# A change to a kernel

A Trainium2 kernel in raw Bass. Each change is traced through the code before it is run; then its result is given, and at the end why.

## The inputs

From the reference program:

~~~python
kernel_name = 'mk_seq_preln_d2_jaxref_r8_7814f9'
~~~

The reference program's inputs, by name, type and shape:

~~~text
L0_attn_x: float32 [8, 512, 128]
L0_attn_w: float32 [384, 128]
L0_attn_w_out: float32 [128, 128]
L0_ffn_router_w: float32 [8, 128]
L0_ffn_w1: float32 [8, 128, 512]
L0_ffn_b1: float32 [8, 512]
L0_ffn_w2: float32 [8, 512, 128]
L0_ffn_b2: float32 [8, 128]
L1_attn_w_attn: float32 [128, 144]
L1_attn_w_proj: float32 [128, 128]
L1_ffn_w_freq_real: float32 [128, 128]
L1_ffn_w_freq_imag: float32 [128, 128]
L1_ffn_bias: float32 [128]
~~~

## The kernel

This version passes the check below. Parts that the changes do not touch are left out, as marked.

~~~python
from contextlib import ExitStack
import concourse.bass as bass
from concourse import mybir
F32 = mybir.dt.float32
BF16 = mybir.dt.bfloat16
U32 = mybir.dt.uint32
I32 = mybir.dt.int32
ALU = mybir.AluOpType
ACT = mybir.ActivationFunctionType
AX = mybir.AxisListType
P = 128
HEADS = 16
# ... lines 13 to 15 left out
class Signal:
    START = 1
    def __init__(self, sem, per, step=1):
        self.sem, self.per, self.step = sem, per, step
    def at(self, turn, nth):
        return turn * (self.per * self.step) + (nth * self.step + self.START)
    def total(self, raised):
        return raised + self.START
def build(nc, x_in, w_qkv, w_out, router_w, w1, b1, w2, b2, w_attn, w_proj, wf_re, wf_im, f_bias,
          consts, out, layout):
    B, T, D = x_in.shape
    E, _, H = w1.shape
    NT = T // P
    L = D // HEADS
    CAP = max(1, int(T * 2.0 / E) + 1)
    HC = H // P
    SCALE = float(L) ** -0.5
    BE = B * E
# ... lines 34 to 37 left out
    with ExitStack() as ctx:
        def sb(name, shape, dt=F32):
            return ctx.enter_context(nc.sbuf_tensor(name, shape, dt))
        made = []
        def signal(name, per=1, step=1):
            made.append(Signal(ctx.enter_context(nc.semaphore(name)), per, step))
            return made[-1]
        def psum(name, banks):
            return ctx.enter_context(nc.psum_tensor(name, [P, 512 * banks], F32))
        bank = {i: psum(f"bank{i}", 1) for i in (0, 1, 2, 7)}
        wide, wide2 = psum("wide", 2), psum("wide2", 2)
        bank[5], bank[6] = wide2[:, 0:512], wide2[:, 512:1024]
        x_sb = sb("x_sb", [P, B, NT, D])
# ... lines 51 to 54 left out
        ident, tri, ones = const("ident"), const("tri"), const("ones")
        dft_c, dft_s, dft_ns = const("dft_c"), const("dft_s"), const("dft_ns")
        blockdiag, seqmask = const("blockdiag"), const("seqmask")
# ... lines 58 to 62 left out
        w1_sb = sb("w1_sb", [P, E, H])
        w2_sb = sb("w2_sb", [P, E, HC, D])
        b1_raw = sb("b1_raw", [E * HC, P])
        b1T = sb("b1T", [P, E * HC])
        b2rep = sb("b2rep", [P, D])
# ... lines 68 to 74 left out
        rest_l = sb("rest_l", [P, T])
        st6 = sb("st6", [P, 2, NT, 6])
        mvt = sb("mvt", [P, 2, NT, 2])
        mv = sb("mv", [P, B, NT, 2])
        sd = sb("sd", [P, B, NT])
        rstd = sb("rstd", [P, B, NT])
        xln = sb("xln", [P, NT, D])
        xT = sb("xT", [P, T])
        passed = signal("waits_passed")
        def waits_end(engine):
            engine.sem_inc(passed.sem, 1)
        stage = [ExitStack()]
        def new_stage():
            stage[0].close()
# ... lines 89 to 95 stand in the diff
        NW = 9
        NWE = 2 + B
        s_prep_t = signal("prep_transposed")
# ... lines 99 to 119 stand in the diff
                 w2.rearrange("e (c p) d -> p (e c) d", p=P)),
            ):
                sp.dma_start(dst, src).then_inc(s_we.sem, 16)
            for b in range(B):
                sp.dma_start(b2rep[BE + b * E:BE + (b + 1) * E, :], b2).then_inc(s_we.sem, 16)
        def prep_act(q):
            for dst, src in (
# ... lines 127 to 133 left out
                (wp_sb[:, :], w_proj),
                (fb_sb[:, :], f_bias.rearrange("(a d) -> a d", a=1).broadcast_to([P, D])),
# ... lines 136 to 142 stand in the diff
                nc.tensor.transpose(bank[0][:, g * D:(g + 1) * D], wq_raw[:, g, :], ident)
            nc.tensor.transpose(bank[1][:, 0:E], r_raw[:, :], ident[0:E, 0:E])
            nc.tensor.transpose(bank[1][:, 64:64 + E * HC], b1_raw[:, :], ident[0:E * HC, 0:E * HC])
# ... lines 146 to 153 left out
        def prep_dve(dve):
            dve.wait_ge(s_c.sem, s_c.total(16))
            nc.vector.tensor_copy(ident_bf[:, :], ident).then_inc(s_idb.sem, 1)
            dve.wait_ge(s_prep_t.sem, s_prep_t.total(1))
            nc.vector.tensor_copy(wqT[:, :], bank[0][:, 0:3 * D]).then_inc(s_prep_v.sem, 1)
            nc.vector.tensor_copy(rT[:, :], bank[1][:, 0:E]).then_inc(s_prep_v.sem, 1)
            nc.vector.tensor_copy(b1T[:, :], bank[1][:, 64:64 + E * HC]).then_inc(s_prep_v.sem, 1)
            nc.vector.tensor_copy(a12[:, :, :].rearrange("p a d -> p (a d)"),
# ... lines 162 to 181 stand in the diff
                waits_end(dve)
                for r in range(n):
                    for k in range(NT):
                        ins = nc.vector.bn_aggr(mvt[:, r, k, :], st6[:, r, k, :])
# ... lines 186 to 211 stand in the diff
        a_qmax, a_qc, a_qe, a_qsum = A("q_max"), A("q_shifted"), A("q_exp"), A("q_sum")
        a_kn, a_den, a_rden, a_qs = A("k_norm_psum"), A("denominator"), A("denominator_inverse"), A("q_soft")
        a_kv, a_cum, a_prod, a_red = A("outer", NT), A("outer_sums_psum", NT), A("q_times_sums", NT), A("y_intra", NT)
# ... lines 215 to 221 stand in the diff
        qmax = scratch("qmax", [P, NT * HEADS])
        q_sh = scratch("q_sh", [P, NT, D])
# ... lines 224 to 240 left out
        def dve_lin_qsum(dve, b):
            dve.wait_ge(a_qe.sem, a_qe.at(b, 1))
            dve.wait_ge(a_den.sem, a_den.at(b, 0))
            nc.vector.tensor_reduce(qsum[:, :], by_head(qe[:, :, :]), AX.X, ALU.add).then_inc(a_qsum.sem, 1)
        def dve_lin_den(dve, b):
# ... lines 246 to 248 left out
            nc.vector.tensor_tensor(by_head(den[:, :, :]), psN[:, :].rearrange("p (kh l) -> p kh l", l=L),
                                    qsum[:, :].unsqueeze(2).broadcast_to([P, NT * HEADS, L]),
                                    ALU.mult).then_inc(a_den.sem, 1)
# ... lines 252 to 256 left out
        def dve_lin_prod(dve, b, k):
# ... lines 258 to 260 left out
            nc.vector.tensor_tensor(
                prod[:, k % 2, :].rearrange("p (hl m) -> p hl m", m=L),
                wide[:, :].rearrange("p (hl m) -> p hl m", m=L),
                qs[:, k, :].unsqueeze(2).broadcast_to([P, D, L]), ALU.mult).then_inc(a_prod.sem, 1)
        def dve_lin_reduce(dve, b, k):
# ... lines 266 to 268 left out
            nc.vector.tensor_reduce(
                y_in[:, k, :].rearrange("p (h m) -> p h m", m=L),
                prod[:, k % 2, :].rearrange("p (h l m) -> p h m l", l=L, m=L), AX.X, ALU.add).then_inc(a_red.sem, 1)
        def dve_lin_state(dve, b):
            dve.wait_ge(a_stp.sem, a_stp.at(b, 1))
            dve.wait_ge(a_yTp.sem, a_yTp.at(b, 0))
            nc.vector.tensor_tensor(state[:, :, :], psS[:, 0:(NT - 1) * D].rearrange("p (k d) -> p k d", d=D),
                                    blockdiag.unsqueeze(1).broadcast_to([P, NT - 1, D]), ALU.mult).then_inc(a_st.sem, 1)
        def dve_lin_residual(dve, b):
            dve.wait_ge(a_o.sem, a_o.at(b, 1))
            nc.vector.tensor_tensor(x_sb[:, b, :, :], x_sb[:, b, :, :],
                                    psN[:, :].rearrange("p (k d) -> p k d", d=D), ALU.add).then_inc(a_x.sem, 1)
        def dve_lin_stats(dve, b):
            dve.wait_ge(a_x.sem, a_x.at(b, 1))
# ... lines 283 to 324 left out
        def act_lin_kx_qv(act, b, par, k, first=False):
# ... lines 326 to 386 left out
        def pool_lin_outer(pool, b, par, k, first=False):
# ... lines 388 to 418 left out
        def pe_lin_xT(pe, b, first=False):
# ... lines 420 to 433 left out
        def pe_lin_key_sums(pe, b, par, first=False):
            pe.wait_ge(a_kxe.sem, a_kxe.at(b, 1))
            if not first:
                pe.wait_ge(a_x.sem, a_x.at(b - 1, 0))
# ... lines 438 to 477 left out
        def pe_lin_project(pe, b, last=False):
# ... lines 479 to 505 left out
        def lin_pe(pe):
# ... lines 507 to 518 left out
            pe_lin_project(pe, B - 1, last=True)
        R = lambda name, per=1, step=1: signal("route_" + name, per, step)
        r_xln, r_xTp, r_xT, r_lgp, r_lg = R("xln", NT), R("xT_psum"), R("xT"), R("logits_psum"), R("logits")
        r_soft, r_exp = R("softmax_steps"), R("exp")
# ... lines 523 to 529 stand in the diff
        TOP = P // 8
        new_stage()
        lg = scratch("lg", [P, NT, B, E])
        rmax = scratch("rmax", [P, NT * B])
        sc = scratch("sc", [P, NT, B, E])
        scT = scratch("scT", [BE, T])
        work = scratch("work", [BE, T])
        slot_v = scratch("slot_v", [BE, P + 8])
        slot_t = scratch("slot_t", [BE, P + 8], U32)
# ... lines 539 to 545 stand in the diff
        rx = scratch("rx", [P, B, NT, D])
        rxT = scratch("rxT", [P, 2, T])
        psRT, psLG = (bank[0], bank[2]), (bank[1], bank[7])
        seq_base = const("seq_base")
        xln_dram = nc.dram_tensor("xln_dram", (B * T, D), F32, kind="Internal").ap()
        x_dram = nc.dram_tensor("x_dram", (B * T, D), F32, kind="Internal").ap()
        def of_sequence(dram, b):
            return dram[b * T:(b + 1) * T, :].rearrange("(k p) d -> p k d", p=P)
        def route_dve(dve):
            for b in range(B):
                for k in range(NT):
                    nc.vector.tensor_scalar(rx[:, b, k, :], x_sb[:, b, k, :], mv[:, b, k, 0:1],
                                            rstd[:, b, k:k + 1], ALU.subtract, ALU.mult).then_inc(r_xln.sem, 1)
# ... lines 559 to 565 left out
            nc.vector.tensor_reduce(rmax[:, :], rows(lg), AX.X, ALU.add).then_inc(r_soft.sem, 1)
# ... lines 567 to 569 left out
            nc.vector.tensor_tensor(rows(sc), rows(lg), spread, ALU.mult).then_inc(r_soft.sem, 1)
            dve.wait_ge(r_scTp.sem, r_scTp.total(1))
            nc.vector.tensor_copy(work[:, :], bank[0][0:BE, :]).then_inc(r_scT.sem, 1)
            nc.vector.tensor_copy(scT[:, :], bank[0][0:BE, :]).then_inc(r_scT.sem, 1)
            dve.wait_ge(r_scT.sem, r_scT.total(2))
            for n in range(TOP + 1):
                eight = slice(8 * n, 8 * n + 8)
                if n:
                    dve.wait_ge(r_rep.sem, r_rep.total(n))
                nc.vector.max(slot_v[:, eight], work[:, :]).then_inc(r_top.sem, 1)
                dve.wait_ge(r_top.sem, r_top.total(n + 1))
                nc.vector.max_index(slot_t[:, eight], slot_v[:, eight], work[:, :]).then_inc(r_at.sem, 1)
                if n < TOP:
# ... lines 583 to 601 stand in the diff
        def route_pool(pool):
            pool.wait_ge(a_x.sem, a_x.total(B))
            nc.gpsimd.iota(tokens[:, :], [[1, T]], base=0, channel_multiplier=0).then_inc(r_tok.sem, 1)
# ... lines 605 to 607 left out
        def act_route_logits(act, b, par):
            act.wait_ge(r_lgp.sem, r_lgp.at(b, 1))
            nc.scalar.activation(lg[:, :, b, :], psLG[par][:, 0:NT * E].rearrange("p (k e) -> p k e", e=E),
# ... lines 611 to 637 left out
        def route_pe(pe):
# ... lines 639 to 645 left out
            for k in range(NT):
                ins = nc.tensor.transpose(bank[0][0:BE, k * P:(k + 1) * P],
                                          sc[:, k, :, :].rearrange("p b e -> p (b e)"), ident)
# ... lines 649 to 673 stand in the diff
        hl = scratch("hl", [P, E, HC, B])
        ylT = scratch("ylT", [P, B, E])
        rest_r = scratch("rest_r", [P, B, D])
        x_row = scratch("x_row", [P, 2, B, D])
# ... lines 678 to 690 stand in the diff
            nc.gpsimd.indirect_dma_start(
                out=x_row[:, e % 2, b, :], out_offset=None, in_=xln_dram,
                in_offset=bass.IndirectOffsetOnAxis(ap=row_u[:, b * E + e:b * E + e + 1], axis=0)).then_inc(m_g[e % 2][b // G], 16)
        def pool_moe_scatter(pool, e, b):
            if e:
                pool.wait_ge(m_sc[b], 16 * e)
            nc.gpsimd.indirect_dma_start(
                out=x_dram, out_offset=bass.IndirectOffsetOnAxis(ap=row_u[:, b * E + e:b * E + e + 1], axis=0),
# ... lines 699 to 710 stand in the diff
                        pool.wait_ge(m_xgp, 2 * e)
# ... lines 712 to 721 stand in the diff
            nc.vector.tensor_copy(xgT[:, half, :], psX[half][:, :]).then_inc(m_xg, 1)
        def dve_moe_gated(dve, e, half):
# ... lines 724 to 777 stand in the diff
                pe.wait_ge(m_xg, 2 * (e - 1) + half + 1)
# ... lines 779 to 846 stand in the diff
                pe_moe_output(pe, e, 1, range(0, 2))
# ... lines 848 to 853 stand in the diff
        q_kpart, q_qpart, q_v, q_kx, q_qx = Q("k_parts", 5), Q("q_parts", 5), Q("v"), Q("k_slots", PARTS), Q("q_slots", NT * (PARTS - 1))
# ... lines 855 to 860 left out
        NM = len(max_units)
# ... lines 862 to 895 left out
        MAX_STEPS = range(2, 14)
        max_in, at_unit = {}, 0
        for s in MAX_STEPS:
            count = -(-(NM - at_unit) // (MAX_STEPS[-1] + 1 - s))
# ... lines 900 to 925 left out
        def split(dve, sig, b, whole, rest, parts, ops=range(2 * PARTS - 1)):
            for n in ops:
# ... lines 928 to 930 left out
                if n % 2 == 0:
                    nc.vector.tensor_copy(part, whole if n == 0 else rest).then_inc(sig.sem, 1)
                else:
                    nc.vector.tensor_tensor(rest, whole if n == 1 else rest, part, ALU.subtract).then_inc(sig.sem, 1)
# ... lines 935 to 980 left out
        def dve_divide(dve, b, tiles):
            for k in tiles:
# ... lines 983 to 987 left out
                nc.vector.tensor_tensor(y2[:, k, :].rearrange("p (h l) -> p h l", l=L), ps[:, :, 0:L],
                                        rd[:, k % 2, :].unsqueeze(2).broadcast_to([P, HEADS, L]),
                                        ALU.mult).then_inc(q_y.sem, 1)
        def dve_residual(dve, b):
            dve.wait_ge(q_prp.sem, q_prp.at(b, 1))
            nc.vector.tensor_tensor(x_sb[:, b], x_sb[:, b], psM2[1][:, :].rearrange("p (k d) -> p k d", d=D),
                                    ALU.add).then_inc(q_x.sem, 1)
# ... lines 995 to 1025 left out
        def mqa_dve(dve):
# ... lines 1027 to 1029 left out
            nc.vector.tensor_copy(kTe[64:P, :, :], shift_rows[64:P, :].unsqueeze(2).broadcast_to([64, 2, T])).then_inc(q_init.sem, 1)
# ... lines 1031 to 1073 left out
        def pool_turn(pool, b, middle=True, front=True):
            for s in range(STEPS):
                pool_causal(pool, b, 2 * s)
                pool_causal(pool, b, 2 * s + 1)
                if middle and slots_ahead + s < NSLOT:
                    pool_slots(pool, b + 1, slots_ahead + s)
# ... lines 1080 to 1087 stand in the diff
                pool_slots(pool, 1, m)
            pool_turn(pool, 0)
            pool_turn(pool, 1)
            with nc.gpsimd.Fori(1, B // 2 - 1) as i:
# ... lines 1092 to 1190 left out
        def pe_xT(pe, b, first=False):
# ... lines 1192 to 1209 left out
        def pe_kT(pe, b, first=False):
# ... lines 1211 to 1229 left out
        def pe_max(pe, b, par, units, places, first=False, front=True):
            for n in units:
                k, h, nh = max_units[n]
                pe.wait_ge(q_qT.sem, q_qT.at(b, 2 * k + 2))
                place, before = places[n]
# ... lines 1235 to 1339 left out
        def mqa_pe(pe):
# ... lines 1341 to 1348 left out
            for u in range(2 * NT):
# ... lines 1350 to 1352 left out
                elif u % 2 and u > 1:
                    pe_max(pe, 0, 0, [n for n in range(NM) if max_units[n][0] == u // 2 - 1],
                           place_at_start, first=True)
# ... lines 1356 to 1373 left out
        def dve_filter_xln(dve, b, par):
            for k in range(NT):
                nc.vector.tensor_scalar(fx[:, par, k, :], x_sb[:, b, k, :], mv[:, b, k, 0:1],
                                        rstd[:, b, k:k + 1], ALU.subtract, ALU.mult).then_inc(f_xln.sem, 1)
        def dve_filter_residual(dve, b, par):
            dve.wait_ge(f_yp.sem, f_yp.at(b, 1))
            dve.wait_ge(f_b.sem, f_b.at(b, 1))
            nc.vector.tensor_tensor(x_sb[:, b], x_sb[:, b], psFY[par][:, :].rearrange("p (k d) -> p k d", d=D),
                                    ALU.add).then_inc(f_x.sem, 1)
# ... lines 1383 to 1392 left out
        def filter_pool(pool):
            with nc.gpsimd.Fori(0, B) as i:
                pool.wait_ge(f_xln.sem, f_xln.at(i, NT))
                nc.gpsimd.tensor_tensor(x_sb[:, i], x_sb[:, i], fb_sb[:, :].unsqueeze(1).broadcast_to([P, NT, D]),
                                        ALU.add).then_inc(f_b.sem, 1)
# ... lines 1398 to 1430 left out
        def filter_sync(sp):
            with nc.sync.Fori(0, B) as i:
                sp.wait_ge(f_x.sem, f_x.at(i, 1))
                sp.dma_start(out[i].rearrange("(k p) d -> p k d", p=P), x_sb[:, i]).then_inc(f_out.sem, 16)
            sp.wait_ge(f_out.sem, f_out.total(16 * B))
        block = ctx.enter_context(nc.Block())
# ... lines 1437 to 1443 stand in the diff
            filter_sync(sp)
# ... lines 1445 to 1454 stand in the diff
            ln3.act_std(act)
            mqa_act(act)
            ln4.act_std(act)
            filter_act(act)
        @block.tensor
# ... lines 1460 to 1482 stand in the diff
            ln3.dve_rstd(dve)
            mqa_dve(dve)
            ln4.dve_rstd(dve)
# ... lines 1486 to 1512 left out
    layout, at = {}, 0
# ... lines 1514 to 1521 left out
def kernel(**inputs):
# ... lines 1523 to 1531 left out
    for name, a in arrays.items():
        args.append(nc.dram_tensor(name, a.shape, mybir.dt.from_np(a.dtype), kind="ExternalInput").ap())
# ... lines 1534 to 1537 left out
~~~

## The check

Each version is built for the chip and then run in the instruction-level simulator with its race detector on. The run must end, and the outputs must be finite and agree with the reference within bounds. A version can fail by a data race, a semaphore race, a deadlock, NaN or inf, wrong values, a read of memory that it has not written, or a refusal by the build. The simulator fills memory that was never written with NaN and refuses most reads of bytes that still belong to an earlier tile.

## Change 1, to the kernel above

~~~diff
--- before.py
+++ after.py
@@ -89,7 +89,7 @@
             stage[0] = ctx.enter_context(ExitStack())
         def scratch(name, shape, dt=F32):
             return stage[0].enter_context(nc.sbuf_tensor(name, shape, dt))
-        s_x = [signal(f"x_loaded_half_{i}", B // 2, 16) for i in range(2)]
+        s_x = signal("x_loaded", 1, 16)
         s_w = signal("weights_loaded", 1, 16)
         s_we = signal("expert_weights_loaded", 1, 16)
         s_c = signal("consts_loaded", 1, 16)
@@ -99,21 +99,14 @@
         s_prep_v = signal("prep_evacuated")
         s_idb = signal("ident_bf_ready")
         s_started = ctx.enter_context(nc.semaphore("signals_started"))
-        LIN, ALL = 1, 2
         def start_signals(pool):
-            for s in made[:made_to_lin]:
+            for s in made:
                 pool.sem_inc(s.sem, Signal.START)
             pool.sem_inc(s_started, 1)
-            for s in made[made_to_lin:]:
-                pool.sem_inc(s.sem, Signal.START)
-            pool.sem_inc(s_started, 1)
-        def x_loads(sp, i):
-            for b in range(i * B // 2, (i + 1) * B // 2):
-                sp.dma_start(x_sb[:, b], x_in[b].rearrange("(k p) d -> p k d", p=P)).then_inc(s_x[i].sem, 16)
         def prep_sync(sp):
-            x_loads(sp, 0)
             sp.dma_start(cst[:, :], consts).then_inc(s_c.sem, 16)
-            x_loads(sp, 1)
+            for b in range(B):
+                sp.dma_start(x_sb[:, b], x_in[b].rearrange("(k p) d -> p k d", p=P)).then_inc(s_x.sem, 16)
             for dst, src in (
                 (w1_sb[:, :, :], w1.rearrange("e d h -> d e h")),
                 (w2_sb[:, :, :, :].rearrange("p e c d -> p (e c) d"),
@@ -136,7 +129,7 @@
             ):
                 q.dma_start(dst, src).then_inc(s_w.sem, 16)
         def prep_pe(pe):
-            pe.wait_ge(s_started, LIN)
+            pe.wait_ge(s_started, 1)
             pe.wait_ge(s_c.sem, s_c.total(16))
             pe.wait_ge(s_w.sem, s_w.total(16 * NW))
             for g in range(3):
@@ -162,20 +155,22 @@
                                   bank[2][:, 0:2 * D]).then_inc(s_prep_v.sem, 1)
             dve.wait_ge(s_prep_t.sem, s_prep_t.total(2))
             nc.vector.tensor_scalar(m_sb[:, :], bank[5][:, 0:D], 1.0 / D, None, ALU.mult).then_inc(s_prep_v.sem, 1)
-        ln_ve, ln_sd, ln_rstd = signal("ln_var_eps"), signal("ln_std"), signal("ln_rstd")
         class LayerNorm:
-            def __init__(self, tag, nth):
-                self.nth = nth
+            def __init__(self, tag):
                 self.six = signal(f"{tag}_bn_stats")
                 self.agg = signal(f"{tag}_bn_aggr")
                 self.mv = signal(f"{tag}_mean_var")
-                self.ve, self.sd, self.rstd = ln_ve, ln_sd, ln_rstd
+                self.ve = signal(f"{tag}_var_eps")
+                self.sd = signal(f"{tag}_std")
+                self.rstd = signal(f"{tag}_rstd")
             def dve_sequences(self, dve, i, n=1):
+                self.dve_sequences_of(dve, i, n * i, n)
+            def dve_sequences_of(self, dve, i, first, n=1):
                 dve.wait_ge(self.agg.sem, self.agg.at(i, 0))
                 waits_end(dve)
                 for r in range(n):
                     for k in range(NT):
-                        ins = nc.vector.bn_stats(st6[:, r, k, :], x_sb[:, n * i + r, k, :])
+                        ins = nc.vector.bn_stats(st6[:, r, k, :], x_sb[:, first + r, k, :])
                 ins.then_inc(self.six.sem, 1)
                 dve.wait_ge(self.six.sem, self.six.at(i, 1))
                 dve.wait_ge(self.mv.sem, self.mv.at(i, 0))
@@ -186,26 +181,22 @@
                 ins.then_inc(self.agg.sem, 1)
                 dve.wait_ge(self.agg.sem, self.agg.at(i, 1))
                 for r in range(n):
-                    ins = nc.vector.tensor_copy(mv[:, n * i + r, :, :], mvt[:, r, :, :])
+                    ins = nc.vector.tensor_copy(mv[:, first + r, :, :], mvt[:, r, :, :])
                 ins.then_inc(self.mv.sem, 1)
-            def dve_rstd(self, dve):
-                self.dve_var_eps(dve, B)
-                self.dve_inverse(dve)
-            def dve_var_eps(self, dve, turns):
+            def dve_rstd(self, dve, turns=B):
                 dve.wait_ge(self.mv.sem, self.mv.total(turns))
                 nc.vector.tensor_scalar(sd[:, :, :], mv[:, :, :, 1], EPS, None, ALU.add).then_inc(self.ve.sem, 1)
-            def dve_inverse(self, dve):
-                dve.wait_ge(self.sd.sem, self.sd.total(self.nth))
+                dve.wait_ge(self.sd.sem, self.sd.total(1))
                 nc.vector.reciprocal(rstd[:, :, :], sd[:, :, :]).then_inc(self.rstd.sem, 1)
-                dve.wait_ge(self.rstd.sem, self.rstd.total(self.nth))
+                dve.wait_ge(self.rstd.sem, self.rstd.total(1))
             def act_std(self, act):
-                act.wait_ge(self.ve.sem, self.ve.total(self.nth))
+                act.wait_ge(self.ve.sem, self.ve.total(1))
                 nc.scalar.activation(sd[:, :, :], sd[:, :, :], ACT.Sqrt).then_inc(self.sd.sem, 1)
         def normalise(s_xln, i):
             for k in range(NT):
                 nc.vector.tensor_scalar(xln[:, k, :], x_sb[:, i, k, :], mv[:, i, k, 0:1],
                                                    rstd[:, i, k:k + 1], ALU.subtract, ALU.mult).then_inc(s_xln.sem, 1)
-        ln1, ln2, ln3, ln4 = (LayerNorm(f"ln{n}", n) for n in range(1, 5))
+        ln1, ln2, ln3, ln4 = (LayerNorm(f"ln{n}") for n in range(1, 5))
         A = lambda name, per=1: signal("lin_" + name, per)
         a_xln, a_xTp, a_xT = A("xln", NT), A("xT_psum"), A("xT")
         a_qkv, a_qv, a_kx, a_kxe = A("qkv_psum", NT), A("qv", NT), A("exp_k", NT), A("exp_k_eps")
@@ -215,7 +206,6 @@
         a_stp, a_st = A("state_psum"), A("state")
         a_qsTp, a_qsT, a_yTp, a_yT = A("q_soft_T_psum"), A("q_soft_T"), A("yT_psum"), A("yT")
         a_o, a_x = A("projected_psum"), A("x_updated")
-        made_to_lin = len(made)
         new_stage()
         qv = scratch("qv", [P, 2, 2, NT, D])
         kx = scratch("kx", [P, 2, NT, D])
@@ -523,7 +513,7 @@
         MAX, SHIFTED, SUM, INVERSE, SCORES = range(1, 6)
         r_scTp, r_scT, r_top, r_at, r_rep = R("rows_T_psum"), R("scores_T", 2), R("top8"), R("top8_at"), R("replaced")
         r_row, r_last, r_gt, r_lastu = R("rows"), R("last_slot", 2), R("gates_T", 2), R("last_rows")
-        r_slotT = R("slots_T", 2)
+        r_slotT = R("slots_T", 3)
         r_tok = R("token_numbers")
         r_moved = R("gates_T_moved", 1, 16)
         r_xd = ctx.enter_context(nc.semaphore("route_xln_in_dram"))
@@ -539,7 +529,10 @@
         slot_row = scratch("slot_row", [BE, P + 8])
         last_t = scratch("last_t", [BE, 1])
         last_u = scratch("last_u", [BE, 1], U32)
-        tokens = scratch("tokens", [BE, T], I32)
+        tokens = scratch("tokens", [P, T], I32)
+        tokens_f = scratch("tokens_f", [P, T])
+        slot_f = scratch("slot_f", [BE, P])
+        slot_tok = scratch("slot_tok", [P, BE])
         gates_T = scratch("gates_T", [BE, T])
         row_u = scratch("row_u", [P, BE], U32)
         gate = scratch("gate", [P, B, E])
@@ -583,19 +576,22 @@
                     nc.vector.match_replace(out=work[:, :], in_to_replace=slot_v[:, eight], in_values=work[:, :],
                                             imm_value=-1.0).then_inc(r_rep.sem, 1)
             dve.wait_ge(r_at.sem, r_at.total(TOP + 1))
-            nc.vector.tensor_scalar(slot_row[:, :], slot_t[:, :], seq_base[0:BE, :], None, ALU.add).then_inc(r_row.sem, 1)
+            nc.vector.tensor_scalar(slot_row[:, :], slot_t[:, :], seq_base[0:BE, :], None, ALU.add)
+            nc.vector.tensor_copy(slot_f[:, :], slot_t[:, 0:P]).then_inc(r_row.sem, 1)
             nc.vector.tensor_copy(last_t[:, :], slot_t[:, P:P + 1]).then_inc(r_last.sem, 1)
             dve.wait_ge(r_row.sem, r_row.total(1))
             nc.vector.tensor_copy(last_u[:, :], slot_row[:, P:P + 1]).then_inc(r_lastu.sem, 1)
             dve.wait_ge(r_last.sem, r_last.total(1))
             dve.wait_ge(r_tok.sem, r_tok.total(1))
-            nc.vector.scalar_tensor_tensor(out=rest_l[0:BE, :], in0=tokens[:, :], scalar=last_t[:, 0:1], in1=scT[:, :],
+            nc.vector.scalar_tensor_tensor(out=rest_l[0:BE, :], in0=tokens[0:BE, :], scalar=last_t[:, 0:1], in1=scT[:, :],
                                            op0=ALU.is_equal, op1=ALU.mult).then_inc(r_last.sem, 1)
             nc.vector.scalar_tensor_tensor(out=gates_T[:, :], in0=work[:, :], scalar=-1.0, in1=scT[:, :],
                                            op0=ALU.is_equal, op1=ALU.mult).then_inc(r_gt.sem, 1)
             dve.wait_ge(r_scTp.sem, r_scTp.total(2))
             nc.vector.tensor_copy(row_u[:, :], bank[1][:, 0:BE]).then_inc(r_slotT.sem, 1)
             nc.vector.tensor_copy(gate[:, :, :].rearrange("p b e -> p (b e)"), bank[1][:, BE:2 * BE]).then_inc(r_slotT.sem, 1)
+            nc.vector.tensor_copy(slot_tok[:, :], bank[1][:, 2 * BE:3 * BE]).then_inc(r_slotT.sem, 1)
+            nc.vector.tensor_copy(tokens_f[:, :], tokens[:, :])
             dve.wait_ge(r_gt.sem, r_gt.total(1))
             dve.wait_ge(r_last.sem, r_last.total(2))
             nc.vector.tensor_tensor(gates_T[:, :], gates_T[:, :], rest_l[0:BE, :], ALU.add).then_inc(r_gt.sem, 1)
@@ -649,25 +645,25 @@
             ins.then_inc(r_scTp.sem, 1)
             pe.wait_ge(r_row.sem, r_row.total(1))
             nc.tensor.transpose(bank[1][:, 0:BE], slot_row[:, 0:P], ident[0:BE, 0:BE])
-            nc.tensor.transpose(bank[1][:, BE:2 * BE], slot_v[:, 0:P], ident[0:BE, 0:BE]).then_inc(r_scTp.sem, 1)
+            nc.tensor.transpose(bank[1][:, BE:2 * BE], slot_v[:, 0:P], ident[0:BE, 0:BE])
+            nc.tensor.transpose(bank[1][:, 2 * BE:3 * BE], slot_f[:, :], ident[0:BE, 0:BE]).then_inc(r_scTp.sem, 1)
         def route_sync(sp):
             for b in range(B):
                 sp.wait_ge(r_xln.sem, r_xln.total((b + 1) * NT))
                 sp.dma_start(of_sequence(xln_dram, b), rx[:, b]).then_inc(r_xd, 16)
-            sp.wait_ge(r_gt.sem, r_gt.total(2))
-            sp.dma_start(rest_l[BE:2 * BE, :], gates_T[:, :]).then_inc(r_moved.sem, 16)
         G = B // 2
+        BY_PE = (5, 6, 7)
+        BY_DMA = tuple(b for b in range(B) if b not in BY_PE)
         count = lambda name: ctx.enter_context(nc.semaphore("moe_" + name))
-        m_lg, m_lpsum, m_lsb, m_lh = count("last_gathered"), count("last_in_psum"), count("last_in_sbuf"), count("last_hidden")
-        XT_PSUM, HIDDEN_PSUM, YT_PSUM, Y_PSUM = range(1, 5)
-        XT_SB, BIASED, BIAS_ROWS, YT_SB, LAST_ROWS = range(1, 6)
-        m_restp, m_xr = count("rest_psum"), count("rest_added")
+        m_lg, m_lx, m_lh, m_lsb = count("last_gathered"), count("last_xT"), count("last_hidden"), count("last_rows")
         m_xw = count("x_in_dram")
         m_g = [[count(f"gathered_{par}{half}") for half in range(2)] for par in range(2)]
         m_xgp, m_xg, m_hp, m_h = count("xT_psum"), count("xT"), count("hidden_psum"), count("hidden")
-        m_yp, m_y = count("y_psum"), count("y_gated")
-        m_sc = [count(f"scattered_{b}") for b in range(B)]
-        m_back = [count(f"x_back_{b}") for b in range(B)]
+        m_yp, m_y, m_pl = count("y_psum"), count("y_gated"), count("places")
+        m_full, m_taken, m_restp = count("side_bank_filled"), count("side_bank_emptied"), count("rest_psum")
+        m_sc = {b: count(f"scattered_{b}") for b in BY_DMA}
+        m_back = {b: count(f"x_back_{b}") for b in BY_DMA}
+        m_done = count("x_updated")
         x_last = scratch("x_last", [BE, D])
         xlT = scratch("xlT", [P, BE])
         hl_in = scratch("hl_in", [P, E, HC, B])
@@ -678,13 +674,31 @@
         xgT = scratch("xgT", [P, 2, G * P])
         hT = scratch("hT", [P, 2, HC, G * P])
         yg = scratch("yg", [P, 2, B, D])
-        psX, psH, psYe = (bank[0], bank[1]), (wide[:, 0:512], wide[:, 512:1024], bank[5], bank[6]), (bank[2], bank[7])
+        place = scratch("place", [P, len(BY_PE), T])
+        psX, psH, psYe = (bank[0], bank[1]), (wide[:, 0:512], wide[:, 512:1024], bank[5]), (bank[2], bank[7])
+        side = bank[6]
+        rest_bank = (bank[0], bank[1], bank[5], wide[:, 0:512], wide[:, 512:1024])
         UNITS = 2 * HC
+        LAST_XT, LAST_HIDDEN, LAST_OUTPUT, LAST_T, REST = 0, 1, 2, 3, 4
+        fill_no = {}
+        def note_fill(key):
+            fill_no[key] = len(fill_no) + 1
+        for e in range(E):
+            for b in BY_PE if e else ():
+                note_fill(("scatter", e - 1, b))
+            if e in (LAST_XT, LAST_HIDDEN, LAST_OUTPUT, LAST_T):
+                note_fill(("last", e))
+            for b in BY_PE if e == REST else ():
+                note_fill(("rest", b))
+        for b in BY_PE:
+            note_fill(("scatter", E - 1, b))
         def moe_sync(sp):
-            for b in range(B):
-                sp.wait_ge(m_xr, b + 1)
+            for b in BY_DMA:
+                sp.wait_ge(a_x.sem, a_x.total(B))
                 sp.dma_start(of_sequence(x_dram, b), x_sb[:, b]).then_inc(m_xw, 16)
-            for b in range(B):
+            sp.wait_ge(r_gt.sem, r_gt.total(2))
+            sp.dma_start(rest_l[BE:2 * BE, :], gates_T[:, :]).then_inc(r_moved.sem, 16)
+            for b in BY_DMA:
                 sp.wait_ge(m_sc[b], 16 * E)
                 sp.dma_start(x_sb[:, b], of_sequence(x_dram, b)).then_inc(m_back[b], 16)
         def pool_moe_gather(pool, e, b):
@@ -699,12 +713,12 @@
                 in_=yg[:, e % 2, b, :], in_offset=None, compute_op=ALU.add).then_inc(m_sc[b], 16)
         def moe_pool(pool):
             pool.wait_ge(r_xd, 16 * B)
+            pool.wait_ge(r_slotT.sem, r_slotT.total(1))
+            for b in range(B):
+                pool_moe_gather(pool, 0, b)
             pool.wait_ge(r_lastu.sem, r_lastu.total(1))
             nc.gpsimd.indirect_dma_start(out=x_last[:, :], out_offset=None, in_=xln_dram,
                                          in_offset=bass.IndirectOffsetOnAxis(ap=last_u[:, 0:1], axis=0)).then_inc(m_lg, 16)
-            pool.wait_ge(r_slotT.sem, r_slotT.total(1))
-            for b in range(B):
-                pool_moe_gather(pool, 0, b)
             for e in range(E):
                 if e + 1 < E:
                     if e:
@@ -712,10 +726,9 @@
                     for b in range(B):
                         pool_moe_gather(pool, e + 1, b)
                 if e == 0:
-                    pool.wait_ge(m_xw, 16 * B)
-                for b in range(B):
-                    if b % G == 0:
-                        pool.wait_ge(m_y, 2 * e + b // G + 1)
+                    pool.wait_ge(m_xw, 16 * len(BY_DMA))
+                for b in BY_DMA:
+                    pool.wait_ge(m_y, 2 * e + b // G + 1)
                     pool_moe_scatter(pool, e, b)
         def dve_moe_xT(dve, e, half):
             dve.wait_ge(m_xgp, 2 * e + half + 1)
@@ -724,54 +737,90 @@
             dve.wait_ge(m_yp, 2 * e + half + 1)
             if e == 0:
                 dve.wait_ge(r_slotT.sem, r_slotT.total(2))
-            seqs = slice(half * G, half * G + G)
+            seqs = range(half * G, half * G + G)
             if e >= 2:
-                for b in range(half * G, half * G + G):
-                    dve.wait_ge(m_sc[b], 16 * (e - 1))
+                for b in seqs:
+                    if b in BY_DMA:
+                        dve.wait_ge(m_sc[b], 16 * (e - 1))
+                    else:
+                        dve.wait_ge(m_full, fill_no["scatter", e - 2, b])
+            seqs = slice(seqs[0], seqs[-1] + 1)
             nc.vector.tensor_tensor(yg[:, e % 2, seqs, :], psYe[half][:, :].rearrange("p (b d) -> p b d", d=D),
                                     gate[:, seqs, e].unsqueeze(2).broadcast_to([P, G, D]), ALU.mult).then_inc(m_y, 1)
+        def dve_moe_place(dve, e, j):
+            b = BY_PE[j]
+            if e == 0:
+                dve.wait_ge(r_slotT.sem, r_slotT.total(3))
+            else:
+                dve.wait_ge(m_full, fill_no["scatter", e - 1, b])
+            nc.vector.tensor_scalar(place[:, j, :], tokens_f[:, :], slot_tok[:, b * E + e:b * E + e + 1],
+                                    None, ALU.is_equal).then_inc(m_pl, 1)
+        def dve_moe_add(dve, key, b):
+            dve.wait_ge(m_full, fill_no[key])
+            nc.vector.tensor_tensor(x_sb[:, b], x_sb[:, b], side[:, :].rearrange("p (k d) -> p k d", d=D),
+                                    ALU.add).then_inc(m_taken, 1)
+        def dve_moe_last(dve, stage_no):
+            by_seq = lambda low: seqmask[low:low + BE, :].unsqueeze(2).broadcast_to([BE, B, D])
+            dve.wait_ge(m_full, fill_no["last", stage_no])
+            if stage_no == LAST_XT:
+                nc.vector.tensor_copy(xlT[:, :], side[:, 0:BE]).then_inc(m_taken, 1)
+            elif stage_no == LAST_HIDDEN:
+                nc.vector.tensor_tensor(
+                    hl_in[:, :, :, :].rearrange("p e c b -> p (e c) b"),
+                    side[:, 0:E * HC * B].rearrange("p (n b) -> p n b", b=B),
+                    b1T[:, :].unsqueeze(2).broadcast_to([P, E * HC, B]), ALU.add).then_inc(m_taken, 1)
+                dve.wait_ge(s_we.sem, s_we.total(16 * NWE))
+                nc.vector.tensor_tensor(rest_r[BE:2 * BE, :, :], b2rep[BE:2 * BE, :].unsqueeze(1).broadcast_to([BE, B, D]),
+                                        by_seq(BE), ALU.mult).then_inc(m_lsb, 1)
+            elif stage_no == LAST_OUTPUT:
+                nc.vector.tensor_copy(ylT[:, :, :].rearrange("p b e -> p e b"),
+                                      side[:, 0:BE].rearrange("p (e b) -> p e b", b=B)).then_inc(m_taken, 1)
+            else:
+                nc.vector.tensor_tensor(rest_r[0:BE, :, :], side[0:BE, 0:D].unsqueeze(1).broadcast_to([BE, B, D]),
+                                        by_seq(0), ALU.mult).then_inc(m_taken, 1)
         def moe_dve(dve):
-            dve.wait_ge(m_lpsum, XT_PSUM)
-            nc.vector.tensor_copy(xlT[:, :], psYe[0][:, 0:BE]).then_inc(m_lsb, 1)
             dve_moe_xT(dve, 0, 0)
             dve_moe_xT(dve, 0, 1)
-            dve.wait_ge(m_lpsum, HIDDEN_PSUM)
-            nc.vector.tensor_tensor(
-                hl_in[:, :, :, :].rearrange("p e c b -> p (e c) b"),
-                psYe[1][:, 0:E * HC * B].rearrange("p (n b) -> p n b", b=B),
-                b1T[:, :].unsqueeze(2).broadcast_to([P, E * HC, B]), ALU.add).then_inc(m_lsb, 1)
-            dve.wait_ge(s_we.sem, s_we.total(16 * NWE))
-            by_seq = lambda low: seqmask[low:low + BE, :].unsqueeze(2).broadcast_to([BE, B, D])
-            nc.vector.tensor_tensor(rest_r[BE:2 * BE, :, :], b2rep[BE:2 * BE, :].unsqueeze(1).broadcast_to([BE, B, D]),
-                                    by_seq(BE), ALU.mult).then_inc(m_lsb, 1)
-            dve.wait_ge(m_lpsum, YT_PSUM)
-            nc.vector.tensor_copy(ylT[:, :, :].rearrange("p b e -> p e b"),
-                                  psYe[0][:, 0:BE].rearrange("p (e b) -> p e b", b=B)).then_inc(m_lsb, 1)
-            dve.wait_ge(m_lpsum, Y_PSUM)
-            nc.vector.tensor_tensor(rest_r[0:BE, :, :], psYe[1][0:BE, 0:D].unsqueeze(1).broadcast_to([BE, B, D]),
-                                    by_seq(0), ALU.mult).then_inc(m_lsb, 1)
-            for b in range(B):
-                dve.wait_ge(m_restp, b + 1)
-                nc.vector.tensor_tensor(x_sb[:, b], x_sb[:, b], psYe[b % 2][:, :].rearrange("p (k d) -> p k d", d=D),
-                                        ALU.add).then_inc(m_xr, 1)
             for e in range(E):
+                for b in BY_PE if e else ():
+                    dve_moe_add(dve, ("scatter", e - 1, b), b)
                 dve_moe_gated(dve, e, 0)
                 if e + 1 < E:
                     dve_moe_xT(dve, e + 1, 0)
                     dve_moe_xT(dve, e + 1, 1)
                 dve_moe_gated(dve, e, 1)
-            for b in range(B):
-                dve.wait_ge(m_back[b], 16)
-                ln3.dve_sequences(dve, b)
+                for j in range(len(BY_PE)):
+                    dve_moe_place(dve, e, j)
+                if ("last", e) in fill_no:
+                    dve_moe_last(dve, e)
+                for b in BY_PE if e == REST else ():
+                    dve_moe_add(dve, ("rest", b), b)
+            for b in BY_PE:
+                dve_moe_add(dve, ("scatter", E - 1, b), b)
+            order = BY_PE + BY_DMA
+            for n, b in enumerate(order):
+                if b in BY_PE:
+                    dve.wait_ge(m_taken, fill_no["scatter", E - 1, b])
+                else:
+                    j = BY_DMA.index(b)
+                    dve.wait_ge(m_back[b], 16)
+                    dve.wait_ge(m_restp, j + 1)
+                    nc.vector.tensor_tensor(x_sb[:, b], x_sb[:, b], rest_bank[j].rearrange("p (k d) -> p k d", d=D),
+                                            ALU.add).then_inc(m_done, 1)
+                    dve.wait_ge(m_done, j + 1)
+                ln3.dve_sequences_of(dve, n, b)
         def moe_act(act):
-            act.wait_ge(m_lsb, BIASED)
-            nc.scalar.activation(hl[:, :, :, :], hl_in[:, :, :, :], ACT.Gelu).then_inc(m_lh, 1)
             for e in range(E):
                 for u in range(UNITS):
                     half, c = divmod(u, HC)
                     act.wait_ge(m_hp, UNITS * e + u + 1)
-                    nc.scalar.activation(hT[:, half, c, :], psH[u % 4], ACT.Gelu,
+                    if e:
+                        act.wait_ge(m_yp, 2 * (e - 1) + half + 1)
+                    nc.scalar.activation(hT[:, half, c, :], psH[(UNITS * e + u) % 3], ACT.Gelu,
                                          bias=b1T[:, e * HC + c:e * HC + c + 1]).then_inc(m_h, 1)
+                if e == LAST_HIDDEN:
+                    act.wait_ge(m_taken, fill_no["last", LAST_HIDDEN])
+                    nc.scalar.activation(hl[:, :, :, :], hl_in[:, :, :, :], ACT.Gelu).then_inc(m_lh, 1)
         def pe_moe_xT(pe, e, half):
             pe.wait_ge(m_g[e % 2][half], 16 * G * (e // 2 + 1))
             if e:
@@ -779,68 +828,67 @@
             for j in range(G):
                 ins = nc.tensor.transpose(psX[half][:, j * P:(j + 1) * P], x_row[:, e % 2, half * G + j, :], ident)
             ins.then_inc(m_xgp, 1)
-        def pe_moe_hidden(pe, e, half):
+        def pe_moe_hidden(pe, e, u):
+            half, c = divmod(u, HC)
+            n = UNITS * e + u
             pe.wait_ge(m_xg, 2 * e + half + 1)
-            for c in range(HC):
-                u = half * HC + c
-                if UNITS * e + u >= 4:
-                    pe.wait_ge(m_h, UNITS * e + u - 3)
-                nc.tensor.matmul(psH[u % 4], w1_sb[:, e, c * P:(c + 1) * P], xgT[:, half, :],
-                                 start=True, stop=True).then_inc(m_hp, 1)
+            if n >= 3:
+                pe.wait_ge(m_h, n - 2)
+            nc.tensor.matmul(psH[n % 3], w1_sb[:, e, c * P:(c + 1) * P], xgT[:, half, :],
+                             start=True, stop=True).then_inc(m_hp, 1)
         def pe_moe_output(pe, e, half, seqs=range(G)):
             pe.wait_ge(m_h, UNITS * e + HC * (half + 1))
             if e:
                 pe.wait_ge(m_y, 2 * (e - 1) + half + 1)
-            else:
-                pe.wait_ge(m_xr, B)
             for j in seqs:
                 for c in range(HC):
                     ins = nc.tensor.matmul(psYe[half][:, j * D:(j + 1) * D], hT[:, half, c, j * P:(j + 1) * P],
                                            w2_sb[:, e, c, :], start=c == 0, stop=c == HC - 1)
             if seqs[-1] == G - 1:
                 ins.then_inc(m_yp, 1)
-        def pe_moe_last_hidden(pe):
-            pe.wait_ge(m_lsb, XT_SB)
-            for e in range(E):
-                for c in range(HC):
-                    at = (e * HC + c) * B
-                    ins = nc.tensor.matmul(psYe[1][:, at:at + B], w1_sb[:, e, c * P:(c + 1) * P],
-                                           xlT[:, :].rearrange("p (b e) -> p e b", e=E)[:, e, :], start=True, stop=True)
-            ins.then_inc(m_lpsum, 1)
-        def pe_moe_last_output(pe):
-            pe.wait_ge(m_lh, 1)
-            for e in range(E):
-                for c in range(HC):
-                    ins = nc.tensor.matmul(psYe[0][:, e * B:(e + 1) * B], w2_sb[:, e, c, :], hl[:, e, c, :],
-                                           start=c == 0, stop=c == HC - 1)
-            ins.then_inc(m_lpsum, 1)
-        def pe_moe_rest(pe):
-            pe.wait_ge(m_lsb, YT_SB)
-            nc.tensor.transpose(psYe[1][0:BE, 0:D], ylT[:, :, :].rearrange("p b e -> p (b e)"), ident).then_inc(m_lpsum, 1)
-            pe.wait_ge(m_lsb, LAST_ROWS)
-            pe.wait_ge(r_moved.sem, r_moved.total(16))
-            for b in range(B):
-                if b >= 2:
-                    pe.wait_ge(m_xr, b - 1)
-                for k in range(NT):
-                    ins = nc.tensor.matmul(psYe[b % 2][:, k * D:(k + 1) * D], rest_l[:, k * P:(k + 1) * P],
-                                           rest_r[:, b, :], start=True, stop=True)
-                ins.then_inc(m_restp, 1)
+        def pe_moe_scatter(pe, e, b):
+            pe.wait_ge(m_y, 2 * e + b // G + 1)
+            pe.wait_ge(m_pl, len(BY_PE) * e + BY_PE.index(b) + 1)
+            pe.wait_ge(m_taken, fill_no["scatter", e, b] - 1)
+            for k in range(NT):
+                ins = nc.tensor.matmul(side[:, k * D:(k + 1) * D], place[:, BY_PE.index(b), k * P:(k + 1) * P],
+                                       yg[:, e % 2, b, :], start=True, stop=True)
+            ins.then_inc(m_full, 1)
+        def pe_moe_last(pe, stage_no):
+            if fill_no["last", stage_no] > 1:
+                pe.wait_ge(m_taken, fill_no["last", stage_no] - 1)
+            if stage_no == LAST_XT:
+                pe.wait_ge(m_lg, 16)
+                ins = nc.tensor.transpose(side[:, 0:BE], x_last[:, :], ident[0:BE, 0:BE])
+            elif stage_no == LAST_HIDDEN:
+                for e in range(E):
+                    for c in range(HC):
+                        at = (e * HC + c) * B
+                        ins = nc.tensor.matmul(side[:, at:at + B], w1_sb[:, e, c * P:(c + 1) * P],
+                                               xlT[:, :].rearrange("p (b e) -> p e b", e=E)[:, e, :], start=True, stop=True)
+            elif stage_no == LAST_OUTPUT:
+                pe.wait_ge(m_lh, 1)
+                for e in range(E):
+                    for c in range(HC):
+                        ins = nc.tensor.matmul(side[:, e * B:(e + 1) * B], w2_sb[:, e, c, :], hl[:, e, c, :],
+                                               start=c == 0, stop=c == HC - 1)
+            else:
+                ins = nc.tensor.transpose(side[0:BE, 0:D], ylT[:, :, :].rearrange("p b e -> p (b e)"), ident)
+            ins.then_inc(m_full, 1)
+        def pe_moe_rest(pe, b, into):
+            for k in range(NT):
+                ins = nc.tensor.matmul(into[:, k * D:(k + 1) * D], rest_l[:, k * P:(k + 1) * P],
+                                       rest_r[:, b, :], start=True, stop=True)
+            return ins
         def moe_pe(pe):
             pe.wait_ge(s_we.sem, s_we.total(16 * NWE))
-            pe.wait_ge(m_lg, 16)
-            nc.tensor.transpose(psYe[0][:, 0:BE], x_last[:, :], ident[0:BE, 0:BE]).then_inc(m_lpsum, 1)
-            pe_moe_last_hidden(pe)
             pe_moe_xT(pe, 0, 0)
             pe_moe_xT(pe, 0, 1)
-            pe_moe_hidden(pe, 0, 0)
-            pe_moe_last_output(pe)
-            pe_moe_hidden(pe, 0, 1)
-            pe_moe_rest(pe)
             for e in range(E):
-                if e:
-                    pe_moe_hidden(pe, e, 0)
-                    pe_moe_hidden(pe, e, 1)
+                for u in range(UNITS):
+                    pe_moe_hidden(pe, e, u)
+                    if e and u % 2 and u // 2 < len(BY_PE):
+                        pe_moe_scatter(pe, e - 1, BY_PE[u // 2])
                 pe_moe_output(pe, e, 0)
                 if e + 1 < E:
                     pe_moe_xT(pe, e + 1, 0)
@@ -848,6 +896,22 @@
                 if e + 1 < E:
                     pe_moe_xT(pe, e + 1, 1)
                 pe_moe_output(pe, e, 1, range(2, G))
+                if ("last", e) in fill_no:
+                    pe_moe_last(pe, e)
+                if e == REST:
+                    pe.wait_ge(m_lsb, 1)
+                    pe.wait_ge(r_moved.sem, r_moved.total(16))
+                    for b in BY_PE:
+                        pe.wait_ge(m_taken, fill_no["rest", b] - 1)
+                        pe_moe_rest(pe, b, side).then_inc(m_full, 1)
+            for j, b in enumerate(BY_DMA):
+                if j < 2:
+                    pe.wait_ge(m_xg, 2 * E - 2 + j + 1)
+                else:
+                    pe.wait_ge(m_h, UNITS * E)
+                pe_moe_rest(pe, b, rest_bank[j]).then_inc(m_restp, 1)
+                if j < len(BY_PE):
+                    pe_moe_scatter(pe, E - 1, BY_PE[j])
         Q = lambda name, per=1, step=1: signal("mqa_" + name, per, step)
         q_init, q_zero = Q("buffers_set"), Q("rows_zeroed")
         q_xln, q_xTp, q_xT, q_qkvp, q_qkv = Q("xln", NT), Q("xT_psum"), Q("xT"), Q("qkv_psum", 2), Q("qkv", 2)
@@ -1080,8 +1144,9 @@
                 if front and s >= SLOT_STEP:
                     pool_slots(pool, b + 2, s - SLOT_STEP)
         def mqa_pool(pool):
-            for b in range(B):
+            for b in BY_DMA:
                 pool.wait_ge(m_back[b], 16)
+            pool.wait_ge(m_taken, len(fill_no))
             nc.gpsimd.memset(kTm[64:P, :], 0.0).then_inc(q_zero.sem, 1)
             nc.gpsimd.memset(qT[64:P, :, :, :], 0.0).then_inc(q_zero.sem, 1)
             for m in range(slots_ahead):
@@ -1437,7 +1502,7 @@
         @block.sync
         def _(sp):
             prep_sync(sp)
-            sp.wait_ge(s_started, ALL)
+            sp.wait_ge(s_started, 1)
             route_sync(sp)
             moe_sync(sp)
             mqa_sync(sp)
@@ -1445,10 +1510,9 @@
         @block.scalar
         def _(act):
             prep_act(act)
-            act.wait_ge(s_started, LIN)
+            act.wait_ge(s_started, 1)
             ln1.act_std(act)
             lin_act(act)
-            act.wait_ge(s_started, ALL)
             ln2.act_std(act)
             route_act(act)
             moe_act(act)
@@ -1460,23 +1524,19 @@
         def _(pe):
             prep_pe(pe)
             lin_pe(pe)
-            pe.wait_ge(s_started, ALL)
             route_pe(pe)
             moe_pe(pe)
             mqa_pe(pe)
             filter_pe(pe)
         @block.vector
         def _(dve):
-            dve.wait_ge(s_started, LIN)
-            for i in range(B // 2):
-                if i % 2 == 0:
-                    dve.wait_ge(s_x[i // 2].sem, s_x[i // 2].total(16 * B // 2))
+            dve.wait_ge(s_started, 1)
+            dve.wait_ge(s_x.sem, s_x.total(16 * B))
+            with nc.vector.Fori(0, B // 2) as i:
                 ln1.dve_sequences(dve, i, 2)
-            ln1.dve_var_eps(dve, B // 2)
+            ln1.dve_rstd(dve, B // 2)
             prep_dve(dve)
-            ln1.dve_inverse(dve)
             lin_dve(dve)
-            dve.wait_ge(s_started, ALL)
             ln2.dve_rstd(dve)
             route_dve(dve)
             moe_dve(dve)
~~~

### Trace

1. The diff in order.
 - `s_x` becomes one signal for all B loads.
 - `start_signals` raises every signal and bumps `s_started` once; each wait for LIN or ALL becomes 1.
 - `LayerNorm` gets its own ve, sd and rstd signals, plus `dve_sequences_of(dve, i, first, n)`.
 - Routing: `tokens` grows to P rows; `tokens_f`, `slot_f` and `slot_tok` are new; a third transpose goes into bank[1]; `r_slotT` has per 3; the `gates_T` move shifts to `moe_sync`.
 - MoE: sequences 5, 6, 7 are scattered by matmul through `side` = bank[6], 0 to 4 by DMA. `psH` has three banks, `rest_bank` five. `m_full`, `m_taken`, `m_pl` and `m_done` are new.
 - `mqa_pool` waits on five `m_back` and `m_taken`.
 - The first LN loop becomes a Fori over B // 2.

2. Sizes. `rest_bank` has five entries, so B = 8 and G = 4. `psX` halves hold G*P = 512 columns. `x_sb[:, b]` against a bank gives NT*D = 512, so D = 128, NT = 4, T = 512. `rest_l[BE:2*BE]` within 128 rows permits E = 8, BE = 64. HC = 4 fits, UNITS = 8.

3. Start-up. Can a wait pass early? `s_x.total(128)` = 129 needs all eight loads and the START. `s_c.total(16)` = 17 needs both as well. DVE, ACT, PE and SP all wait `s_started` 1, raised after every START. This closes.

4. LayerNorm. ln1 makes four turns with first = 2*i, and `dve_rstd(dve, B // 2)` waits mv total 4, raised four times. `ve`, `sd` and `rstd` are each raised once per instance and waited at total(1). ACT needs only ve before Sqrt, so DVE waiting on `sd` ahead of `prep_dve` makes no cycle. ln3 turns n = 0..7 visit 5,6,7,0,1,2,3,4; mv total 8 matches.

5. Routing. `slot_row` is written without an increment, and `slot_f` raises `r_row`. DVE is strict FIFO by the Trainium skill's PSUM page, and the later instruction carries the signal, as with `ins.then_inc` elsewhere. PE waits `r_row` and transposes three blocks into bank[1] columns 0:64, 64:128, 128:192. DVE waits `r_scTp.total(2)`, then fills `row_u`, `gate`, `slot_tok`, raising `r_slotT` three times. `tokens` is written in all 128 rows by iota, and `r_tok` was waited before `tokens_f` is copied.

6. Is `tokens_f` complete before `dve_moe_place` reads it? The copy has no increment, but later DVE copies raise `m_xg`; PE, ACT and PE follow, and `dve_moe_gated` waits `m_yp` before the first place. Ordered by that chain.

7. The numbers in `fill_no`: last 0 = 1; scatter 0 = 2,3,4; last 1 = 5; scatter 1 = 6,7,8; last 2 = 9; scatter 2 = 10..12; last 3 = 13; scatter 3 = 14..16; rest = 17..19; scatter 4 = 20..22; 5 = 23..25; 6 = 26..28; 7 = 29..31. PE issues scatter e-1 after u = 1, 3, 5, then last, then rest: the same order. DVE adds, then last, then rest: the same. Each take raises `m_taken` once; the second op of LAST_HIDDEN raises `m_lsb` instead. Total 31.

8. Do PE and DVE lock up? Middle trip e = 2: DVE waits fill 6; PE needs hidden(2,0) and (2,1), hence `m_xg` 5 from the trip before, `m_y` 4, `m_pl` 4 and `m_taken` 5. All are raised in trip 1. At e = 1 ACT, after its units, waits `m_taken` 5; DVE reaches it after `m_yp` 4, which needs `m_h` 16, already raised. No cycle.

9. Side-bank contents. scatter(e,b) waits `m_taken` at fill - 1, so DVE has emptied the bank. Each k matmul has start=True on its own columns and nothing accumulates across them. LAST_OUTPUT closes each c group before the next begins, as the skill's PSUM rules require. The one-hot `place[p, t]` times `yg[p]` gives the right rows: `slot_f` holds the index before `seq_base` is added.

10. Reuse. `psH[n % 3]` waits `m_h` ≥ n-2, so unit n-3 is read. `yg` at e ≥ 2 waits `m_sc` 16*(e-1) or the fill of scatter e-2. `place` is rewritten after `m_full` of scatter e-1. `hT` waits `m_yp` of e-1. `xgT` is rewritten after `m_xgp`, issued behind all hidden matmuls of the prior expert; the skill states that MATMULs complete in program order.

11. The tail. rest(0) and rest(1) wait `m_xg` 15 and 16, so `psX` is read; rest(2..4) wait `m_h` 64. DVE waits `m_back[b]`, `m_restp` j+1, adds, waits `m_done` j+1. For 5..7 it waits `m_taken` 29..31 before statistics. `m_xw` reads `x_sb` before scatters begin (`m_xw` 80), and reload waits `m_sc` 128.

12. `rest_l` and `rest_r`. The DMA into rows 64:128 follows `r_gt` 2, and PE waits `r_moved`. `rest_r` rows 64:128 are covered by `m_lsb` 1, rows 0:64 by `m_taken` 13, below the 16 that PE waits. Closed.

13. `mqa_pool` clears `kTm` and `qT`, which reuse this stage's space. Are all readers finished? `m_taken` 31 proves PE through scatter(7,7), issued after rest(2). rest(3) and rest(4) follow it, reading scratch `rest_r[:, 3]` and `[:, 4]`. No `m_restp` wait stands on Pool, and `m_back` descends from `m_y` 16, which precedes them. The order is thus missing logically. It matters only if `kTm` or `qT` covers those 1024 bytes, roughly 39 to 41 KiB into the stage; the scratch lines that place them are left out, so no overlap is shown.

14. Space and operands. The stage gains about 9 KiB, to roughly 84 KiB, beside persistent tensors; no limit is near on the printed sizes. The semaphores grow by about five. Every new DVE operand is fp32 SBUF or one PSUM input, and GpSimd touches no PSUM.

15. Weighing. No printed line yields a certain fault. The riskiest access is the Pool memset against the last two rest matmuls, which would be a data race if the addresses met. The riskiest new sharing on the printed lines is bank[6], closed by `pe.wait_ge(m_taken, fill_no["scatter", e, b] - 1)`. The forecast is a pass, with the memset as the main doubt.

Verdict before the run: it passes the check (chance of passing: 63 in 100).

### Result

The version failed with a data race.

~~~text
PsumBankConflict: PSUM bank conflict (core 0): PE WRITE(bank1) and the earlier DVE READ(bank1) both use PSUM bank 1, partitions 0-31, and nothing orders them: the earlier instruction is DVE instruction #396 and engine PE is only synchronized with DVE instructions through #394.
Prior Instruction I-8089 : DVE TensorCopy out=[dt.float32@slot_tok_set:[[64, 128], [1, 64]]] in=[dt.float32@bank1_set+128:[[512, 128], [1, 64]]]  update:S[route_slots_T]++1
Current Instruction I-2512 :  PE Matmult wait:S[moe_gathered_01]>=64 out=[dt.float32@bank1_set:[[512, 128], [1, 128]]] in=[dt.float32@cst_set:[[1034, 128], [1, 128]], dt.float32@x_row_set+512:[[2048, 128], [1, 128]]] start_tensor_calc=True stop_tensor_calc=True is_transpose=True tile_size=(128, 128) tile_position=(0, 0) 
Prior Instruction Traceback:
  File 
~~~

## Trying a fix

The current line is the PE transpose in `pe_moe_xT(pe, 0, 1)`: it writes `psX[1]`, which is bank[1], after `moe_gathered_01` ≥ 64. The prior line, DVE #396, is the `slot_tok` copy from bank[1]. The gathers wait only `r_slotT.total(1)`, the `row_u` copy, so PE knows DVE through #394; the `gate` copy, #395, is unordered too. The traceback is cut. Previously PE first waited `m_lsb`, raised by DVE after those copies; moving the last-slot work behind expert 0 removed that edge. PE needs `r_slotT.total(3)` before this transpose; holding every gather would also serve, less directly. The same kind of edge is missing in `mqa_pool`: `m_taken` 31 does not cover rest(3) and rest(4), still reading `rest_r`. Overlap is likely but unprinted; `m_restp` 5 closes it.

~~~diff
--- before.py
+++ after.py
@@ -884,4 +884,5 @@
             pe.wait_ge(s_we.sem, s_we.total(16 * NWE))
             pe_moe_xT(pe, 0, 0)
+            pe.wait_ge(r_slotT.sem, r_slotT.total(3))
             pe_moe_xT(pe, 0, 1)
             for e in range(E):
@@ -1148,4 +1149,5 @@
                 pool.wait_ge(m_back[b], 16)
             pool.wait_ge(m_taken, len(fill_no))
+            pool.wait_ge(m_restp, len(BY_DMA))
             nc.gpsimd.memset(kTm[64:P, :], 0.0).then_inc(q_zero.sem, 1)
             nc.gpsimd.memset(qT[64:P, :, :, :], 0.0).then_inc(q_zero.sem, 1)
~~~

`r_slotT` reaches START plus three only after #396, and all three bank[1] copies precede that increment, so the transpose follows every read. The copies need only `r_scTp`, which PE raises earlier, so the wait cannot lock. `m_restp` reaches five without any Pool work of the next stage. No memory or semaphore is added. The run stopped early in the expert stage, so a later fault may still show; the remaining chains recount cleanly, which favours a pass. Chance of passing: 80 in 100.

The patched version passed the check.

The run confirms that the bank[1] conflict is gone; the patched version was not run on a chip. The `r_slotT` wait cures it by adding a missing order. The `m_restp` hunk was not tested alone: the ordering gap is in the printed code, but "Overlap is likely" guesses at left-out lines. The copies also stand in DVE's queue behind the wait on `r_tok`, which Pool raises without that PE work, so the new wait still cannot lock. The first wait holds all PE work behind it and the second all Pool work behind it; the order of work that the change set up stays.

## Why change 1 failed

The rule is in the message and in the Trainium skill's PSUM page: TensorE writing and VectorE reading one bank and quadrant must be ordered, or the chip can raise `PSUM_COLLISION` and the read be wrong. Before the change an increment issued after all of `route_dve` gave that order. The hazard is real on a chip.

The trace in hindsight. Step 5 went wrong by stopping at the reads of bank[1]: "then fills `row_u`, `gate`, `slot_tok`, raising `r_slotT` three times" never asks who overwrites the bank next. Step 10, on reuse, visits `psH`, `yg`, `place`, `hT` and `xgT` but not the first write of `psX`. The printed code showed it: `psX = (bank[0], bank[1])`, the Pool wait at `total(1)`, and the removed block with `pe.wait_ge(m_lsb, XT_SB)`. Listing the waits that left with that block would have exposed the gap.

Step 15 consequently named bank[6] as the riskiest printed sharing, which was wrong, and so was its "No printed line yields a certain fault".

Step 13's ordering gap before the Pool memsets is real in the code, and the patched version closes it. Whether the addresses overlap is not shown, and the message does not concern it. The counts in steps 7, 8 and 14 stand. Step 14's sentence that every new DVE operand is fp32 SBUF or one PSUM input is false, though harmless: the new copies into `slot_f` and `tokens_f` read `slot_t` (U32) and `tokens` (I32). Step 1's "each wait for LIN or ALL becomes 1" is false too, also harmless: the waits for `ALL` on ACT, PE and DVE are removed, and the single earlier wait of each engine covers them.

To carry over. When a block of PE work is moved later, list the waits that leave with it, and for each PSUM bank that PE then writes first, check that the remaining waits, direct or through other engines, order that write after every earlier access by another engine to the same bank and quadrants, newly added ones included, rather than only after the first copy that a DMA chain waited for.
